# Final batch-norm and residual phase: loads, scaling, adding and storing per channel half instead of per image

A Trainium2 kernel in raw Bass, reviewed for correctness before it was run.

## The reference

~~~python
import numpy as np
import jax
import jax.numpy as jnp
def _softmax(x, axis=-1):
    return jax.nn.softmax(x, axis=axis)
def _gelu(x):
    return jax.nn.gelu(x, approximate=True)
def _silu(x):
    return jax.nn.silu(x)
def _sigmoid(x):
    return jax.nn.sigmoid(x)
def _layernorm(x, axis=-1, eps=1e-05):
    m = jnp.mean(x, axis=axis, keepdims=True)
    v = jnp.var(x, axis=axis, keepdims=True)
    return (x - m) / jnp.sqrt(v + eps)
def _scatter_add(tgt, idx, src, axis=0):
    return tgt.at[idx].add(src)
def _segment_sum(src, seg, n):
    return jax.ops.segment_sum(src, seg, n)
kernel_name = 'mk_conv_seq_d2_conv_nchw512_r2_c64233'
def setup_inputs(seed: int=0):
    np.random.seed(seed)
    _w = jnp.asarray
    def _rec_inputs():
        import jax
        import jax.numpy as jnp
        _gk = jax.random.key(seed)
        x = -9.26e-05 + 0.9999 * jax.random.normal(jax.random.fold_in(_gk, 1), (8, 256, 48, 48), jnp.float32)
        return x
    x = _rec_inputs()
    def _L0_conv_setup():
        import jax, jax.numpy as jnp
        import numpy as np
        HEADS = 8
        def _conv1x1(x, W, b):
            return jnp.einsum('nchw,oc->nohw', x, W) + b[None, :, None, None]
        key = jax.random.key(seed)
        ks = jax.random.split(key, 5)
        n, c, h, w = (8, 256, 48, 48)
        kc, vc = (256, 256)
        s = 0.02
        return {'x': jax.random.normal(ks[0], (n, c, h, w), jnp.float32), 'Wk': jax.random.normal(ks[1], (kc, c), jnp.float32) * s, 'bk': jnp.zeros((kc,), jnp.float32), 'Wq': jax.random.normal(ks[2], (kc, c), jnp.float32) * s, 'bq': jnp.zeros((kc,), jnp.float32), 'Wv': jax.random.normal(ks[3], (vc, c), jnp.float32) * s, 'bv': jnp.zeros((vc,), jnp.float32), 'Wp': jax.random.normal(ks[4], (c, vc), jnp.float32) * s, 'bp': jnp.zeros((c,), jnp.float32)}
    _L0_conv_all = _L0_conv_setup()
    _L0_conv_in = {k: v for k, v in _L0_conv_all.items() if k in ('Wk', 'bk', 'Wq', 'bq', 'Wv', 'bv', 'Wp', 'bp')}
    del _L0_conv_all
    def _L1_conv_setup():
        import jax, jax.numpy as jnp
        import numpy as np
        DIM = 8
        HEADS = 32
        INNER = HEADS * DIM
        CIN = 256
        COUT = 256
        SCALE = 5
        G = 3 * HEADS
        EPS_ATT = 1e-15
        EPS_BN = 1e-05
        def _aggreg(qkv, w_dw, w_pw):
            y = jax.lax.conv_general_dilated(qkv, w_dw, window_strides=(1, 1), padding=[(2, 2), (2, 2)], dimension_numbers=('NCHW', 'OIHW', 'NCHW'), feature_group_count=3 * INNER)
            B, C, H, W = y.shape
            yg = y.reshape(B, G, DIM, H, W)
            out = jnp.einsum('gok,bgkhw->bgohw', w_pw, yg)
            return out.reshape(B, C, H, W)
        def _relu_linear_att(qkv):
            B, C, H, W = qkv.shape
            N = H * W
            qkv = qkv.astype(jnp.float32).reshape(B, -1, 3 * DIM, N)
            q = jax.nn.relu(qkv[:, :, :DIM])
            k = jax.nn.relu(qkv[:, :, DIM:2 * DIM])
            v = qkv[:, :, 2 * DIM:]
            v1 = jnp.concatenate([v, jnp.ones_like(v[:, :, :1])], axis=2)
            vk = jnp.einsum('bhdn,bhen->bhde', v1, k)
            out = jnp.einsum('bhde,bhen->bhdn', vk, q)
            out = out[:, :, :-1] / (out[:, :, -1:] + EPS_ATT)
            return out.reshape(B, -1, H, W)
        key = jax.random.key(seed)
        ks = jax.random.split(key, 7)
        B, H, W = (2, 64, 64)
        x = jax.random.normal(ks[0], (B, CIN, H, W), dtype=jnp.float32)
        w_qkv = jax.random.normal(ks[1], (3 * INNER, CIN), dtype=jnp.float32) * 0.02
        w_dw = jax.random.normal(ks[2], (3 * INNER, 1, SCALE, SCALE), dtype=jnp.float32) * 0.05
        w_pw = jax.random.normal(ks[3], (G, DIM, DIM), dtype=jnp.float32) * 0.1
        w_proj = jax.random.normal(ks[4], (COUT, 2 * INNER), dtype=jnp.float32) * 0.02
        bn_gamma = jnp.ones((COUT,), dtype=jnp.float32)
        bn_beta = jnp.zeros((COUT,), dtype=jnp.float32)
        return {'x': x, 'w_qkv': w_qkv, 'w_dw': w_dw, 'w_pw': w_pw, 'w_proj': w_proj, 'bn_gamma': bn_gamma, 'bn_beta': bn_beta}
    _L1_conv_all = _L1_conv_setup()
    _L1_conv_in = {k: v for k, v in _L1_conv_all.items() if k in ('w_qkv', 'w_dw', 'w_pw', 'w_proj', 'bn_gamma', 'bn_beta')}
    del _L1_conv_all
    return {'x': x, 'L0_conv_Wk': _L0_conv_in['Wk'], 'L0_conv_bk': _L0_conv_in['bk'], 'L0_conv_Wq': _L0_conv_in['Wq'], 'L0_conv_bq': _L0_conv_in['bq'], 'L0_conv_Wv': _L0_conv_in['Wv'], 'L0_conv_bv': _L0_conv_in['bv'], 'L0_conv_Wp': _L0_conv_in['Wp'], 'L0_conv_bp': _L0_conv_in['bp'], 'L1_conv_w_qkv': _L1_conv_in['w_qkv'], 'L1_conv_w_dw': _L1_conv_in['w_dw'], 'L1_conv_w_pw': _L1_conv_in['w_pw'], 'L1_conv_w_proj': _L1_conv_in['w_proj'], 'L1_conv_bn_gamma': _L1_conv_in['bn_gamma'], 'L1_conv_bn_beta': _L1_conv_in['bn_beta']}
def reference(x, L0_conv_Wk, L0_conv_bk, L0_conv_Wq, L0_conv_bq, L0_conv_Wv, L0_conv_bv, L0_conv_Wp, L0_conv_bp, L1_conv_w_qkv, L1_conv_w_dw, L1_conv_w_pw, L1_conv_w_proj, L1_conv_bn_gamma, L1_conv_bn_beta):
    import jax
    import jax.numpy as jnp
    def _L0_conv_ref(x, Wk, bk, Wq, bq, Wv, bv, Wp, bp):
        import jax, jax.numpy as jnp
        import numpy as np
        HEADS = 8
        def _conv1x1(x, W, b):
            return jnp.einsum('nchw,oc->nohw', x, W) + b[None, :, None, None]
        n, c, h, w = x.shape
        kc, vc = (Wk.shape[0], Wv.shape[0])
        hk, hv = (kc // HEADS, vc // HEADS)
        hw = h * w
        keys = _conv1x1(x, Wk, bk).reshape(n, HEADS, hk, hw)
        queries = _conv1x1(x, Wq, bq).reshape(n, HEADS, hk, hw)
        values = _conv1x1(x, Wv, bv).reshape(n, HEADS, hv, hw)
        keyS = jax.nn.softmax(keys, axis=3)
        queryS = jax.nn.softmax(queries, axis=2)
        context = jnp.einsum('nhkp,nhvp->nhkv', keyS, values)
        attended = jnp.einsum('nhkv,nhkp->nhvp', context, queryS)
        aggregated = attended.reshape(n, vc, h, w)
        out = _conv1x1(aggregated, Wp, bp) + x
        return out
    def _L1_conv_ref(x, w_qkv, w_dw, w_pw, w_proj, bn_gamma, bn_beta):
        import jax, jax.numpy as jnp
        import numpy as np
        DIM = 8
        HEADS = 32
        INNER = HEADS * DIM
        CIN = 256
        COUT = 256
        SCALE = 5
        G = 3 * HEADS
        EPS_ATT = 1e-15
        EPS_BN = 1e-05
        def _aggreg(qkv, w_dw, w_pw):
            y = jax.lax.conv_general_dilated(qkv, w_dw, window_strides=(1, 1), padding=[(2, 2), (2, 2)], dimension_numbers=('NCHW', 'OIHW', 'NCHW'), feature_group_count=3 * INNER)
            B, C, H, W = y.shape
            yg = y.reshape(B, G, DIM, H, W)
            out = jnp.einsum('gok,bgkhw->bgohw', w_pw, yg)
            return out.reshape(B, C, H, W)
        def _relu_linear_att(qkv):
            B, C, H, W = qkv.shape
            N = H * W
            qkv = qkv.astype(jnp.float32).reshape(B, -1, 3 * DIM, N)
            q = jax.nn.relu(qkv[:, :, :DIM])
            k = jax.nn.relu(qkv[:, :, DIM:2 * DIM])
            v = qkv[:, :, 2 * DIM:]
            v1 = jnp.concatenate([v, jnp.ones_like(v[:, :, :1])], axis=2)
            vk = jnp.einsum('bhdn,bhen->bhde', v1, k)
            out = jnp.einsum('bhde,bhen->bhdn', vk, q)
            out = out[:, :, :-1] / (out[:, :, -1:] + EPS_ATT)
            return out.reshape(B, -1, H, W)
        residual = x
        qkv = jnp.einsum('oc,bchw->bohw', w_qkv, x)
        qkv_ms = jnp.concatenate([qkv, _aggreg(qkv, w_dw, w_pw)], axis=1)
        out = _relu_linear_att(qkv_ms).astype(qkv_ms.dtype)
        out = jnp.einsum('oc,bchw->bohw', w_proj, out)
        mean = jnp.mean(out, axis=(0, 2, 3), keepdims=True)
        var = jnp.var(out, axis=(0, 2, 3), keepdims=True)
        out = (out - mean) * jax.lax.rsqrt(var + EPS_BN)
        out = out * bn_gamma[None, :, None, None] + bn_beta[None, :, None, None]
        return out + residual
    def _gn(v, G=32, eps=1e-05):
        B_, C_, H_, W_ = v.shape
        g = v.reshape(B_, G, C_ // G, H_, W_)
        m = jnp.mean(g, axis=(2, 3, 4), keepdims=True)
        s = jnp.var(g, axis=(2, 3, 4), keepdims=True)
        return ((g - m) / jnp.sqrt(s + eps)).reshape(v.shape)
    def _ln_c(v, eps=1e-06):
        m = jnp.mean(v, axis=1, keepdims=True)
        s = jnp.var(v, axis=1, keepdims=True)
        return (v - m) / jnp.sqrt(s + eps)
    def _ln_t(v, eps=1e-05):
        m = jnp.mean(v, axis=-1, keepdims=True)
        s = jnp.var(v, axis=-1, keepdims=True)
        return (v - m) / jnp.sqrt(s + eps)
    def _to_tokens(v):
        B_, C_, H_, W_ = v.shape
        return v.reshape(B_, C_, H_ * W_).transpose(0, 2, 1)
    def _from_tokens(t, like):
        B_, C_, H_, W_ = like.shape
        return t.transpose(0, 2, 1).reshape(B_, C_, H_, W_)
    x = _L0_conv_ref(x, L0_conv_Wk, L0_conv_bk, L0_conv_Wq, L0_conv_bq, L0_conv_Wv, L0_conv_bv, L0_conv_Wp, L0_conv_bp)
    x = _L1_conv_ref(x, L1_conv_w_qkv, L1_conv_w_dw, L1_conv_w_pw, L1_conv_w_proj, L1_conv_bn_gamma, L1_conv_bn_beta)
    return x
_drawn_inputs = setup_inputs
def setup_inputs(seed=0):
    import zlib
    import numpy as np
    out = dict(_drawn_inputs(seed))
    spreads = {'L0_conv_bk': (0.0, 0.8),
     'L0_conv_bq': (0.0, 0.8),
     'L0_conv_bv': (0.0, 0.1),
     'L0_conv_bp': (0.0, 0.1),
     'L1_conv_bn_gamma': (1.0, 0.2),
     'L1_conv_bn_beta': (0.0, 0.1)}
    factors = {'L0_conv_Wk': 8.0, 'L0_conv_Wq': 8.0}
    for name, (base, spread) in spreads.items():
        noise = np.random.default_rng([zlib.crc32(name.encode()), seed]).standard_normal(out[name].shape)
        drawn = base * np.exp(spread * noise) if base else spread * noise
        out[name] = jnp.asarray(drawn.astype(out[name].dtype))
    for name, factor in factors.items():
        out[name] = (out[name] * factor).astype(out[name].dtype)
    return out
~~~

## The kernel before

This version passed the check below.

Parts that the change does not touch are left out, as marked.

~~~python
from contextlib import ExitStack
import concourse.bass as bass
from concourse import mybir
from concourse.alu_op_type import AluOpType as ALU
ACT = mybir.ActivationFunctionType
F32 = mybir.dt.float32
F32R = mybir.dt.float32r
AX = mybir.AxisListType
P = 128
NIMG, C, H, W = 8, 256, 48, 48
HW = H * W
CT = C // P
CHUNK = 8 * W
NCH = HW // CHUNK
HEADS0, HD0 = 8, 32
PAIR = 2 * P
NPAIR = HW // PAIR
DIM, SCALE5 = 8, 5
NU = 6
PARTS = (1, 2, 1, 2, 0, 0)
HALVES = (0, 0, 1, 1, 0, 1)
EPS_ATT, EPS_BN = 1e-15, 1e-5
NG = 8
PY, PX = H // 2, W // 4
PLANE = PY * PX
ROW = PX + 1
PADDED = (PY + 1) * ROW
COLUMNS = (2, 3, 0, 1)
NB = 16
HB = NB // 2
KROWS = 3
OUTS = DIM * NG
WINDOW = PY * ROW
HALF = HB * PADDED + ROW
XPART = HW // 4
DT, AG = -(-NG * PADDED // P), HW // (2 * P)
DG = -(-DT // 2)
QPAD = DT * P
REST = 2 * QPAD + 3 * HALF + 2 * HW + HB * PLANE + 2 * (P + 1) - 4 * CT * HW
PRODUCTS = ((0, 0, 0), (0, 1, 0), (2, 0, 1), (2, 1, 1))
SEG = (0, None, DG, 2 * DG)
NTR = 2 * DG
SPIN = HW // 2
SPINS = [[lane // 16 * 16 + 2 * k + lane % 2 for lane in range(32)] for k in range(DIM)]
# ... lines 45 to 55 left out
def cut(array, *shapes):
    pieces, first = [], 0
    for shape in shapes:
        size = 1
        for n in shape:
            size *= n
        names = "abc"[:len(shape)]
        pieces.append(array[:, first:first + size].rearrange(
            f"p ({' '.join(names)}) -> p {' '.join(names)}", **{k: n for k, n in zip(names, shape)}))
        first += size
    return pieces
def phase_l0(nc, dram, sem, ahead, x_out):
    with ExitStack() as ctx:
        def sb(name, shape, dtype=F32):
            return ctx.enter_context(nc.sbuf_tensor(name, shape, dtype))
        def ps(name, shape):
            return ctx.enter_context(nc.psum_tensor(name, shape, F32))
# ... lines 73 to 120 left out
        NW = 6
        PIECES = 4
        PIECE = HW // PIECES
# ... lines 124 to 134 left out
        def _(sp):
# ... lines 136 to 146 left out
            for n in range(NIMG):
# ... lines 148 to 151 left out
                if n == NIMG - 2:
                    sp.wait_ge(x_out[0], 16)
                    sp.dma_start(x1_first[:], dram["x1"][0]).then_inc(x1_in, 16)
                if n:
                    sp.wait_ge(x1_done, pair(n, 0))
                    sp.dma_start(dram["x1"][n - 1], xs[:]).then_inc(x_out[(n - 1) % 2], 16)
                    sp.wait_ge(x_out[(n - 1) % 2], 16 * ((n - 1) // 2 + 1))
                    sp.dma_start(xs[:], dram["x"][n]).then_inc(xs_in, 16)
# ... lines 160 to 162 left out
            sp.wait_ge(x1_done, pair(NIMG, 0))
            sp.dma_start(dram["x1"][NIMG - 1], xs[:]).then_inc(x_out[(NIMG - 1) % 2], 16)
        @block.tensor
        def _(pe):
# ... lines 167 to 301 left out
        def _(act):
# ... lines 303 to 321 left out
            def normalize_gram(n):
                act.wait_ge(rk_ready, n + 1)
                wait_count(act, gT_filled, n)
                for h in range(CT):
                    nc.scalar.activation(gn[:, h], kq[:, slot(n + 1, 1) + h, 0:C], ACT.Copy, scale=rk[:, h:h + 1]).then_inc(gn_ready, 1)
            def copy_gram(n):
                act.wait_ge(gT_filled, n + 1)
# ... lines 329 to 409 left out
        def _(dve):
# ... lines 411 to 431 left out
            def spread_maxima(n):
# ... lines 433 to 437 left out
                for h in range(CT):
                    bias = bkvp[:, 0, h:h + 1]
                    nc.vector.tensor_scalar(kshift[:, h:h + 1], kcol[:, h:h + 1], bias, bias,
                                            ALU.add, ALU.subtract).then_inc(shift_ready, 1)
                dve.wait_ge(shift_ready, CT * (n + 1))
                for h in range(CT):
# ... lines 444 to 448 left out
            def mask_context(n):
                dve.wait_ge(ctx_filled, n + 1)
                wait_count(dve, m_filled, CT * n)
                for h in range(CT):
                    nc.vector.scalar_tensor_tensor(out=ctxm[:, h], in0=ep[:, 1, h * P:(h + 1) * P], scalar=bkvp[:, 1, h:h + 1],
                                                   in1=mask32[:], op0=ALU.add, op1=ALU.mult).then_inc(ctx_masked, 1)
            def merged_low(n):
                for h in range(CT):
                    dve.wait_ge(mthi_ready, CT * n + h + 1)
                    nc.vector.tensor_tensor(mtlo[:, h], kx[:, h, 0:C], mthi[:, h].bitcast(F32), ALU.subtract).then_inc(mtlo_ready, 1)
            def add_q(n, g):
# ... lines 460 to 463 left out
                nc.vector.tensor_tensor(qs[:, n % 2, g].rearrange("p t h d -> p t (h d)"), kq[:, slot(n, g):slot(n, g) + 2, C:2 * C],
                                        bq[:].to_broadcast([P, 2, C]), ALU.add).then_inc(q_added, 1)
            def shift_q(n, g):
                dve.wait_ge(q_added, pair(n, g) + 1)
# ... lines 468 to 471 left out
            def sum_q(n, g):
                dve.wait_ge(q_exp, pair(n, g) + 1)
                nc.vector.tensor_reduce(qsm[:, g % 2], queries(n, g), AX.X, ALU.add).then_inc(q_summed, 1)
                dve.wait_ge(q_summed, pair(n, g) + 1)
                if g == 0:
# ... lines 477 to 483 left out
            def add_x(n, g):
# ... lines 485 to 487 left out
                for m in range(CT):
                    xt = xs[:, m, g * PAIR:(g + 1) * PAIR]
                    last = nc.vector.scalar_tensor_tensor(out=xt, in0=kx[:, g % 2, m * PAIR:(m + 1) * PAIR],
                                                          scalar=bkvp[:, 2, m:m + 1], in1=xt,
                                                          op0=ALU.add, op1=ALU.add)
                last.then_inc(x1_done, 1)
            def outputs(n, nxt):
                for g in range(NPAIR):
# ... lines 496 to 534 left out
def phase_l1(nc, dram, sem, bnst, q, x1, xhi, xlo, work, early, x_again, ahead, x_stored):
    with ExitStack() as ctx:
        def sb(name, shape, dtype=F32):
            return ctx.enter_context(nc.sbuf_tensor(name, shape, dtype))
        def ps(name, shape):
            return ctx.enter_context(nc.psum_tensor(name, shape, F32))
        whi = sb("w1hi", [P, CT, NU, P], F32R)
        wlo = sb("w1lo", [P, CT, NU, P], F32R)
        taps = sb("taps", [P, 2, NB, DIM + KROWS * NG])
        wc = sb("wc", [P, NB, KROWS, DIM, NG])
        spun = sb("spun", [P, 2, SPIN])
        wproj = sb("wproj", [P, 4, C])
# ... lines 547 to 582 left out
        NFIRST, NW = 1, 5
        last_image = NIMG - 1
        NDEN = NCH // 2
        NLAY = 16
        FIRST_TURNS, TURNS = (3, 4, 5, 6), (0, 2, 4, 6)
        X_SPLITS = (1, 3, 4, 6)
        Y_CHUNKS = {1: (0, 1), 2: (2, 3), 3: (4, 5)}
        SPREADS = {(0, 5): range(0, 2), (0, 6): range(2, 5), (0, 7): range(5, 8),
# ... lines 591 to 612 left out
        def y_bank(i, k):
            if i is last_image:
                return pj[:, k % 2]
            return (cv if k % 4 < 2 else tr)[:, k % 2]
        def shares(groups, first, last):
            return [range(groups * max(0, min(c, last) - first) // (last - first),
                          groups * max(0, min(c + 1, last) - first) // (last - first)) for c in range(NG)]
        def unit_at(i, u):
            return (i, u) if u < NU else (i + 1, u - NU)
        block = ctx.enter_context(nc.Block())
        @block.sync
        def _(sp):
# ... lines 625 to 641 left out
            def replica(i, u, h):
# ... lines 643 to 648 left out
                sp.dma_start(rep[:, ring(n, h), 0:size], bass.AP(
                    rows.tensor, rows.offset + h * HB * PADDED, [[NB * PADDED, P // 2], [1, 2], [1, size]])).then_inc(rep_in[ring(n, h)], 16)
            def lay_store(i, u, halves=range(2)):
                for h in halves:
# ... lines 653 to 656 left out
            def lay_load(i, u):
# ... lines 658 to 661 left out
                else:
                    for stored in x_stored:
                        sp.wait_ge(stored, 16 * NIMG // 2)
                    wait_count(sp, y_out, 16 * len(Y_CHUNKS) * i)
                    wait_count(sp, bn_done, 2 * NCH * i)
                for h in range(2):
# ... lines 668 to 696 left out
            def load_x1(i, nxt):
                sp.wait_ge(pj_filled, (i + 1) * (NU * NG))
                sp.dma_start(x1[:], dram["x1"][i + 1 if nxt else i]).then_inc(x_in if nxt else x_again, 16)
            def store_y(at, chunks):
                span = slice(chunks[0] * CHUNK, (chunks[-1] + 1) * CHUNK)
# ... lines 702 to 705 left out
            for i in range(NIMG):
                image(i, i + 1 < NIMG)
            sp.wait_ge(y_out, 16 * len(Y_CHUNKS) * (NIMG - 1))
            sp.wait_ge(cv_filled, NIMG * NU * NG)
            for u in (NU - 2, NU - 1):
# ... lines 711 to 715 left out
            sp.wait_ge(q_copied, 2 * NIMG)
            for n, (y, x, loaded) in enumerate(early):
                if n < len(early) - 1:
                    sp.dma_start(y, dram["y"][n]).then_inc(loaded, 16)
                sp.dma_start(x, dram["x1"][n]).then_inc(loaded, 16)
        @block.tensor
        def _(pe):
# ... lines 723 to 755 left out
            def product(i, p, groups):
                u, source, _ = PRODUCTS[p]
                base = i * NTR + SEG[p]
                last = groups_of(p) - 1
                def step(g):
                    pe.wait_ge(tr_freed, base + g + 1)
# ... lines 762 to 764 left out
                    for t in tiles_of(p, g):
                        mm = nc.tensor.matmul(vk[:, 0:P + 1], kvT[:, g % 2, 0, t, 0:P], kvT[:, g % 2, 1, t, :],
                                              start=(g == 0 and t == 0), stop=(g == last and t == tiles_of(p, g)[-1]))
                    mm.then_inc(vk_step, 1)
                for g in groups:
# ... lines 770 to 784 left out
                    if g >= 1:
                        step(g - 1)
                    if g == last:
                        step(g)
            def turn_product(i, p):
# ... lines 790 to 912 left out
        def _(act):
            act.wait_ge(w_first, 16 * NFIRST)
            nc.scalar.copy(whi[:, :, 0:2], wqkv[:, :, 0:2]).then_inc(w_split, 1)
            def high(i, s):
                act.wait_ge(x_in, 16 * (i + 1))
                nc.scalar.copy(x_part(xhi, s), x_part(x1 if i else x1_first, s)).then_inc(xhi_ready, 1)
            for s in range(4):
                high(0, s)
# ... lines 921 to 956 left out
            def product(i, p, groups):
                base = i * NTR + SEG[p]
                for g in groups:
                    act.wait_ge(tr_filled, base + g + 1)
                    wait_count(act, vk_step, base + (g - 1 if g >= 2 else 0))
                    bank = tr[:, g % 2, :].rearrange("p (x t c) -> p x t c", x=2, t=2)
                    n = len(tiles_of(p, g))
                    if PRODUCTS[p][1] == 0:
                        nc.scalar.activation(kvT[:, g % 2, 0, 0:n, 0:P], bank[:, 0, 0:n], ACT.Relu)
# ... lines 966 to 1044 left out
                round_reciprocals(last_image, d)
            output(last_image, range(NCH))
        @block.gpsimd
        def _(pool):
            nc.gpsimd.memset(rep[:, :, HB * PADDED:], 0.0)
            nc.gpsimd.memset(qpad[:], 0.0).then_inc(zeroed, 1)
            nc.gpsimd.memset(kvT[:, :, 1, :, P:P + 1], 1.0).then_inc(ones_set, 1)
            pool.wait_ge(w_in, 16 * NW)
            def masked(i, p):
                source = PRODUCTS[p][1]
                spread_in = source == 1 and not (i == last_image and p == 3)
                if not spread_in:
                    pool.wait_ge(vk_freed, 2 * i + (p + 1) // 2 + 1)
                    whole, total = vkraw[:, raw_slot(p), 0:P], vkraw[:, raw_slot(p), P:P + 1]
                else:
                    pool.wait_ge(vkd_ready, 2 * i + p // 2 + 1)
                    whole = vkd[:, p // 2, 0:DIM].rearrange("p (x c h) -> p x c h", x=1, h=1).to_broadcast([P, NG, DIM, 2])
                    total = vkd[:, p // 2, DIM:DIM + 1]
                shape = (lambda a: a.rearrange("p (x c h) -> p x c h", x=NG, c=DIM)) if spread_in else (lambda a: a)
                wait_count(pool, sa_filled, 4 * i + p - 1)
                nc.gpsimd.tensor_tensor(shape(vkm[:, p % 2, :]), shape(mask8[:, source]), whole, ALU.mult).then_inc(vkm_ready, 1)
                wait_count(pool, den_filled, NDEN * i)
                nc.gpsimd.tensor_tensor(dsel[:, slot_of(p)].rearrange("p e h -> p (e h)"),
                                        headsel[:, source].rearrange("p e h -> p (e h)"),
                                        total.to_broadcast([P, 64]), ALU.mult).then_inc(dsel_ready, 1)
            def weights(i, u, halves=range(2)):
                for h in halves:
                    blocks = slice(HB * h, HB * h + HB)
                    if h == 0:
                        pool.wait_ge(taps_in[u % 2], 16 * (NU // 2 * i + u // 2 + 1))
                    wait_count(pool, cv_filled, i * (NU * NG) + (u - 1) * NG + 4 * (h + 1))
                    for dy in range(KROWS):
                        op = nc.gpsimd.tensor_tensor(
                            wc[:, blocks, dy],
                            taps[:, u % 2, blocks, 0:DIM].rearrange("p g (c o) -> p g c o", o=1).to_broadcast([P, HB, DIM, NG]),
                            taps[:, u % 2, blocks, DIM + dy * NG:DIM + (dy + 1) * NG].rearrange("p g (c o) -> p g c o", c=1).to_broadcast([P, HB, DIM, NG]),
                            ALU.mult)
                    op.then_inc(wc_ready, 1)
            def attend(i, ds):
                for d in ds:
                    pool.wait_ge(rhi_ready, i * NDEN + d + 1)
                    wait_count(pool, bc_filled, 4 * NCH * i + (8 if d == 2 else 0))
                    nc.gpsimd.tensor_tensor(rlo[:, d % 2, :], rcp[:, (d % 2) * CHUNK:(d % 2 + 1) * CHUNK],
                                            rhi[:, d % 2, :].bitcast(F32), ALU.subtract).then_inc(rlo_ready, 1)
            def low(i, parts):
                for s in parts:
                    pool.wait_ge(xhi_ready, 4 * i + s + 1)
                    nc.gpsimd.tensor_tensor(x_part(xlo, s), x_part(x1, s), x_part(xhi, s).bitcast(F32),
                                            ALU.subtract).then_inc(xlo_front, 1)
            weights(0, 0)
            for i in range(NIMG):
                if i:
                    masked(i - 1, 3)
                weights(i, 1, [0])
                if i:
                    attend(i - 1, [0])
                weights(i, 1, [1])
                if i:
                    attend(i - 1, [1, 2])
                weights(i, 2)
                masked(i, 0)
                weights(i, 3)
                if i:
                    masked(i, 1)
                weights(i, 4)
                if not i:
                    masked(i, 1)
                masked(i, 2)
                if i != last_image:
                    low(i + 1, [0, 1])
                weights(i, 5)
                if i != last_image:
                    weights(i + 1, 0)
            masked(last_image, 3)
            attend(last_image, range(NDEN))
        @block.vector
        def _(dve):
            dve.wait_ge(w_split, 1)
            nc.vector.tensor_tensor(wlo[:, :, 0:2], wqkv[:, :, 0:2], whi[:, :, 0:2].bitcast(F32), ALU.subtract).then_inc(w_split, 1)
            def low(i, parts):
                for s in parts:
                    dve.wait_ge(xhi_ready, 4 * i + s + 1)
                    nc.vector.tensor_tensor(x_part(xlo, s), x_part(x1 if i else x1_first, s), x_part(xhi, s).bitcast(F32),
                                            ALU.subtract).then_inc(xlo_front if s < 2 else xlo_back, 1)
            low(0, range(4))
            dve.wait_ge(w_rest, 1)
            nc.vector.tensor_tensor(wlo[:, :, 2:], wqkv[:, :, 2:], whi[:, :, 2:].bitcast(F32), ALU.subtract).then_inc(w_rest, 1)
            def total(i, p):
                u = PRODUCTS[p][0] + PARTS.index(1)
                for h in range(2):
                    dve.wait_ge(lay_done[u % 2][h], laid_at(i, u))
                wait_count(dve, dsel_ready, 4 * (i - 1) + p + 1)
                nc.vector.tensor_reduce(vkd[:, p // 2, DIM:DIM + 1], kva[:, 0], AX.X, ALU.add)
            def spin(i, p, share):
                first = (2 * i + p // 2) * 16
                kc, vc = kva[:, 0], kva[:, 1]
                if share[0] == 0:
                    for h in range(2):
                        dve.wait_ge(lay_done[(PRODUCTS[p][0] + 1) % 2][h], laid_at(i, PRODUCTS[p][0] + 1))
                def turn(t):
                    piece = slice(t // DIM * SPIN, (t // DIM + 1) * SPIN)
                    wait_count(dve, spun_summed, first + t - 1)
                    nc.vector.stream_shuffle(spun[:, t % 2], vc[:, piece], SPINS[t % DIM]).then_inc(spun_ready, 1)
                def add(t):
                    piece = slice(t // DIM * SPIN, (t // DIM + 1) * SPIN)
                    out = (sums[:, 0] if t < DIM else sums[:, 1])[:, t % DIM:t % DIM + 1]
                    dve.wait_ge(spun_ready, first + t + 1)
                    nc.vector.scalar_tensor_tensor(out=spun[:, t % 2], in0=kc[:, piece], scalar=1.0, in1=spun[:, t % 2],
                                                   op0=ALU.mult, op1=ALU.mult, accum_out=out).then_inc(spun_summed, 1)
                for t in share:
                    if t == 0:
                        turn(0)
                    if t + 1 < 16:
                        turn(t + 1)
                    add(t)
                if share[-1] == 15:
                    dve.wait_ge(spun_summed, first + 16)
                    nc.vector.tensor_tensor(vkd[:, p // 2, 0:DIM], sums[:, 0], sums[:, 1], ALU.add).then_inc(vkd_ready, 1)
            def reciprocals(i, d):
                dve.wait_ge(den_filled, i * NDEN + d + 1)
                wait_count(dve, rlo_ready, i * NDEN + (1 if d == 2 else 0))
                r = rcp[:, (d % 2) * CHUNK:(d % 2 + 1) * CHUNK]
                nc.vector.tensor_scalar(r, ao[:, 0:CHUNK], EPS_ATT, None, ALU.add).then_inc(den_freed, 1)
                dve.wait_ge(den_freed, i * NDEN + d + 1)
                nc.vector.reciprocal(r, r).then_inc(r_ready, 1)
            def normalize(i, ks):
                for k in ks:
                    c, j = k // 4, k % 4
                    dve.wait_ge(bc_filled, 4 * NCH * i + k + 1)
                    qc = q[:, j, c * CHUNK:(c + 1) * CHUNK]
                    nc.vector.tensor_tensor(qc, qc, bc_bank(i, k)[:, :CHUNK], ALU.mult).then_inc(bc_freed, 1)
            def statistics(i, chunks):
                for c in chunks:
                    for m in range(CT):
                        dve.wait_ge(y_freed, 2 * NCH * i + 2 * c + m + 1)
                        nc.vector.bn_stats(bnst_at(i, m, c), q[:, 2 + m, c * CHUNK:(c + 1) * CHUNK]).then_inc(bn_done, 1)
            def bnst_at(i, m, c):
                if isinstance(i, int):
                    return bnst[:, m, i, c, :]
                return bnst[:, m, bass.ds(i, 1), c, :].rearrange("p o s -> p (o s)")
            def image(i, prev):
                if prev:
                    for d in range(NDEN):
                        reciprocals(i - 1, d)
                    normalize(i - 1, range(12))
                if prev:
                    normalize(i - 1, range(12, 4 * NCH))
                total(i, 1)
                spin(i, 1, range(0, 6))
                if prev:
                    statistics(i - 1, Y_CHUNKS[1])
                spin(i, 1, range(6, 10))
                spin(i, 1, range(10, 16))
                if prev:
                    statistics(i - 1, Y_CHUNKS[2])
                if i != last_image:
                    total(i, 3)
                if prev:
                    statistics(i - 1, Y_CHUNKS[3])
                if i != last_image:
                    spin(i, 3, range(0, 3))
                    low(i + 1, [2])
                    spin(i, 3, range(3, 4))
                    low(i + 1, [3])
                    spin(i, 3, range(4, 16))
            image(0, False)
            for i in range(1, NIMG):
                image(i, True)
            reciprocals(last_image, 0)
            reciprocals(last_image, 1)
            normalize(last_image, range(8))
            reciprocals(last_image, 2)
            for c in range(NCH):
                if c + 2 < NCH:
                    normalize(last_image, range(4 * c + 8, 4 * c + 12))
                statistics(last_image, [c])
def phase_out(nc, dram, sem, bnst, q, x1, early, x_again):
    with ExitStack() as ctx:
        def sb(name, shape):
            return ctx.enter_context(nc.sbuf_tensor(name, shape, F32))
        sb("early_x", [P, 2, CT, HW])
        gb = sb("gb", [P, 2, CT])
        agg = sb("agg", [P, CT, 2])
        ve = sb("ve", [P, CT])
        rt = sb("rt", [P, CT])
        r0 = sb("r0", [P, CT])
        t0 = sb("t0", [P, CT])
        sc = sb("sc", [P, CT])
        sh = sb("sh", [P, CT])
        g_in, stat, root, load0, scaled, summed, store0, store1, store2, store3, store4 = (
            sem(f"out_{n}") for n in
            "g_in stat root load0 scaled summed store0 store1 store2 store3 store4".split())
        buffers = ((q[:, 2:4, :], x1[:], load0), *early)
        store = (store0, store1, store2, store3, store4)
        NB = len(buffers)
        order = (NIMG - 1, *range(NIMG - 1))
        block = ctx.enter_context(nc.Block())
        @block.sync
        def _(sp):
            sp.dma_start(gb[:], dram["gb"]).then_inc(g_in, 16)
            for k in range(len(early), NIMG):
                y, x, loaded = buffers[k % NB]
                if k >= NB:
                    sp.wait_ge(store[k % NB], 16 * (k // NB))
                sp.dma_start(y, dram["y"][order[k]]).then_inc(loaded, 16)
                if k > len(early):
                    sp.dma_start(x, dram["x1"][order[k]]).then_inc(loaded, 16)
        @block.scalar
        def _(act):
            def store_out(k):
                act.wait_ge(summed, k + 1)
                act.dma_start(dram["out"][order[k]], buffers[k % NB][0]).then_inc(store[k % NB], 16)
            act.wait_ge(stat, CT + 1)
            nc.scalar.activation(rt[:], ve[:], ACT.Sqrt).then_inc(root, 1)
            act.wait_ge(stat, CT + 9)
            for k in range(NIMG):
                y, _, loaded = buffers[k % NB]
                if k:
                    act.wait_ge(loaded, 32 * (k // NB + (1 if k % NB else 0)))
                for m in range(CT):
                    last = nc.scalar.activation(y[:, m], y[:, m], ACT.Identity, bias=sh[:, m:m + 1], scale=sc[:, m:m + 1])
                last.then_inc(scaled, 1)
                if k:
                    store_out(k - 1)
            store_out(NIMG - 1)
            for r in range(NB):
                act.wait_ge(store[r], 16 * len(range(r, NIMG, NB)))
        @block.vector
        def _(dve):
            done = [0]
            def step(op):
                done[0] += 1
                op.then_inc(stat, 1)
                dve.wait_ge(stat, done[0])
            for m in range(CT):
                step(nc.vector.bn_aggr(agg[:, m], bnst[:, m].rearrange("p i c s -> p (i c s)")))
            step(nc.vector.tensor_scalar(ve[:], agg[:, :, 1], EPS_BN, None, ALU.add))
            dve.wait_ge(root, 1)
            dve.wait_ge(g_in, 16)
            step(nc.vector.reciprocal(r0[:], rt[:]))
            step(nc.vector.tensor_tensor(t0[:], r0[:], r0[:], ALU.mult))
            step(nc.vector.tensor_tensor(t0[:], t0[:], ve[:], ALU.mult))
            step(nc.vector.tensor_scalar(t0[:], t0[:], -0.5, 1.5, ALU.mult, ALU.add))
            step(nc.vector.tensor_tensor(r0[:], r0[:], t0[:], ALU.mult))
            step(nc.vector.tensor_tensor(sc[:], r0[:], gb[:, 0], ALU.mult))
            step(nc.vector.tensor_tensor(t0[:], agg[:, :, 0], sc[:], ALU.mult))
            nc.vector.tensor_tensor(sh[:], gb[:, 1], t0[:], ALU.subtract).then_inc(stat, 1)
            for k in range(NIMG):
                y, x, _ = buffers[k % NB]
                dve.wait_ge(scaled, k + 1)
                if k == 0:
                    dve.wait_ge(x_again, 16)
                nc.vector.tensor_tensor(y, y, x, ALU.add).then_inc(summed, 1)
def build(nc, dram):
    with ExitStack() as ctx:
        def sem(name):
            return ctx.enter_context(nc.semaphore(name))
        bnst = ctx.enter_context(nc.sbuf_tensor("bnst", [P, CT, NIMG, NCH, 6], F32))
        first = -(-nc.sbuf_base // 32) * 32
        x1_first = nc.alloc_sbuf_tensor_at("x1_first", [P, CT, HW], F32, offset=first + 2 * CT * HW * 4)
        wqkv = nc.alloc_sbuf_tensor_at("wqkv1", [P, CT, NU, P], F32, offset=nc.sbuf_top - CT * NU * P * 4)
        ahead = (x1_first, wqkv, sem("l1_x_in"), sem("l1_w_first"))
        x_stored = (sem("l0_x_out0"), sem("l0_x_out1"))
        phase_l0(nc, dram, sem, ahead, x_stored)
        q = ctx.enter_context(nc.sbuf_tensor("q", [P, 4, HW], F32))
        x1 = ctx.enter_context(nc.sbuf_tensor("x1", [P, CT, HW], F32))
        xlo = nc.alloc_sbuf_tensor_at("x1lo", [P, CT, HW], F32R, offset=nc.sbuf_base - CT * HW * 4)
        y_third = nc.alloc_sbuf_tensor_at("y_third", [P, CT, HW], F32, offset=nc.sbuf_base)
        xhi = ctx.enter_context(nc.sbuf_tensor("x1hi", [P, CT, HW], F32R))
        work = ctx.enter_context(nc.sbuf_tensor("work", [P, 4 * CT * HW + REST + 2 * CHUNK], F32))
        x_again = sem("out_x_again")
        parts = cut(work, *[(CT, HW)] * 4)
        xb = nc.alloc_sbuf_tensor_at("xb", [P, 2, CT, HW], F32, offset=-(-nc.sbuf_base // 32) * 32)
        early = ((parts[0], parts[1], sem("out_load1")), (parts[2], parts[3], sem("out_load2")),
                 (y_third[:], xb[:, 0], sem("out_load3")), (q[:, 0:2, :], xb[:, 1], sem("out_load4")))
        phase_l1(nc, dram, sem, bnst, q, x1, xhi, xlo, work, early, x_again, ahead, x_stored)
        phase_out(nc, dram, sem, bnst, q, x1, early, x_again)
def layouts(inputs):
    import numpy as np
    a = {n: np.ascontiguousarray(v) for n, v in inputs.items()}
    def columns(v, parts):
        return v.reshape(parts, P).T
    out = {}
    x = a["x"].reshape(NIMG, CT, P, PY, 2, PX, 4)[..., list(COLUMNS)]
    out["x"] = x.transpose(0, 2, 1, 4, 6, 3, 5).reshape(NIMG, P, CT, HW)
    wkqv = np.concatenate([a["L0_conv_Wk"].T, a["L0_conv_Wq"].T, a["L0_conv_Wv"].T], 1)
    out["wkqv"] = wkqv.reshape(CT, P, 3 * C).transpose(1, 0, 2)
    out["wp"] = a["L0_conv_Wp"].T.reshape(CT, P, C).transpose(1, 0, 2)
    out["xT"] = out["x"].reshape(NIMG, P, CT, HW // P, P).transpose(0, 4, 3, 2, 1).reshape(NIMG, P, HW // P, C)
    out["bq"] = np.broadcast_to(a["L0_conv_bq"], (P, 1, C))
    out["bkvp"] = np.stack([columns(a[f"L0_conv_b{k}"], CT) for k in "kvp"], 1)
    rows = np.array([[3 * DIM * h + DIM * PARTS[u] + d for h in range(16 * HALVES[u], 16 * HALVES[u] + 16)
                      for d in range(DIM)] for u in range(NU)])
    by_dim = rows.reshape(NU, NB, DIM).transpose(0, 2, 1).reshape(NU, P)
    wq = a["L1_conv_w_qkv"][by_dim]
    out["wqkv"] = wq.transpose(2, 0, 1).reshape(CT, P, NU, P).transpose(1, 0, 2, 3)
    pw = a["L1_conv_w_pw"][rows[:, ::DIM] // DIM]
    pwe = np.broadcast_to(pw.transpose(3, 0, 1, 2)[:, None], (NG, DIM, 2, NU, NB, DIM)).reshape(P, NU, NB, DIM)
    dw = a["L1_conv_w_dw"].reshape(-1, SCALE5, SCALE5)[rows].reshape(NU, NB, DIM, SCALE5, SCALE5)
    dwe = np.zeros((2, DIM, 2, 4, NU, NB, KROWS, 2, 4), dw.dtype)
    for s in range(2):
        for ry in range(2):
            for xi in range(4):
                for k in range(KROWS):
                    for r in range(2):
                        for xo in range(4):
                            dy, dx = 2 * k + ry - r, 4 * s + xi - COLUMNS[xo]
                            if 0 <= dy < SCALE5 and 0 <= dx < SCALE5:
                                dwe[s, :, ry, xi, :, :, k, r, xo] = dw[:, :, :, dy, dx].transpose(2, 0, 1)
    dwe = dwe.transpose(2, 3, 1, 0, 4, 5, 6, 7, 8).reshape(P, NU, NB, KROWS * NG)
    out["taps"] = np.concatenate([pwe, dwe], 3).transpose(1, 0, 2, 3)
    out["gb"] = np.stack([columns(a["L1_conv_bn_gamma"], CT), columns(a["L1_conv_bn_beta"], CT)], 1)
    k = np.arange(P)
    out["ident"] = np.eye(P, dtype=np.float32)
    out["mask32"] = (k[:, None] // HD0 == k[None] // HD0).astype(np.float32)
    group = np.stack([k % NB, 8 * (k % 2) + 2 * (k // 32) + k // 16 % 2])
    place = DIM * group + np.stack([k // NB, k // 2 % DIM])
    wproj = a["L1_conv_w_proj"].T.reshape(2, 2, P, C)
    out["wproj"] = np.stack([wproj[s, h, place[s]] for s in range(2) for h in range(2)], 1)
    out["mask8"] = (group.T[:, :, None] == group[None]).astype(np.float32)
    out["headsel"] = (group.T[:, :, None, None] + NB * np.arange(2)[:, None] == np.arange(32)).astype(np.float32)
    j = np.arange(4)
    row, half = k[:, None, None, None], NB * np.arange(2)[None, :, None, None]
    out["spread"] = ((row // 32 == j[None, None, :, None]) & (row % 32 == half + group[j // 2])).astype(np.float32)
    return {n: np.ascontiguousarray(v) for n, v in out.items()}
def kernel(**inputs):
    import numpy as _np
    import concourse.bacc as _bacc
    from concourse.bass_utils import run_bass_kernel_spmd as _run
    nc = _bacc.Bacc("TRN2", target_bir_lowering=False, num_devices=1, dynamic_dma_scratch_size=256)
    arrays, dram = {}, {}
    for name, a in layouts(inputs).items():
        arrays[f"in_{name}"] = a
        dram[name] = nc.dram_tensor(f"in_{name}", a.shape, mybir.dt.from_np(a.dtype), kind="ExternalInput").ap()
    for name in ("x1", "y"):
        dram[name] = nc.dram_tensor(f"scratch_{name}", (NIMG, P, CT, HW), F32).ap()
    dram["padded"] = nc.dram_tensor("scratch_padded", (2, NG, P, PADDED), F32).ap()
    dram["phases"] = nc.dram_tensor("scratch_phases", (2, NG, P, PLANE), F32).ap()
    dram["out"] = nc.dram_tensor("out_0", (NIMG, P, CT, HW), F32, kind="ExternalOutput").ap()
    build(nc, dram)
    r = _run(nc, [arrays], core_ids=[0])
    got = r.results[0]["out_0"]
    got = got.reshape(NIMG, P, CT, 2, 4, PY, PX)[:, :, :, :, [COLUMNS.index(k) for k in range(4)]]
    return _np.ascontiguousarray(got.transpose(0, 2, 1, 5, 3, 6, 4)).reshape(NIMG, C, H, W)
~~~

## The change

The output phase scales each stored image by the batch-norm factors, adds the residual and writes the result. It cycles eight images through five buffers. The change splits each image into its two channel tiles, so that ScalarE, VectorE, the output stores and the refills of reused buffers hand over halves. A refill of half a buffer can then start once that half has been stored, which shortens the pipeline at the end of the kernel.

~~~diff
--- before.py
+++ after.py
@@ -1241,35 +1241,38 @@
         block = ctx.enter_context(nc.Block())
         @block.sync
         def _(sp):
             sp.dma_start(gb[:], dram["gb"]).then_inc(g_in, 16)
-            for k in range(len(early), NIMG):
+            sp.dma_start(buffers[NB - 1][0], dram["y"][order[NB - 1]]).then_inc(buffers[NB - 1][2], 16)
+            for k in range(NB, NIMG):
                 y, x, loaded = buffers[k % NB]
-                if k >= NB:
-                    sp.wait_ge(store[k % NB], 16 * (k // NB))
-                sp.dma_start(y, dram["y"][order[k]]).then_inc(loaded, 16)
-                if k > len(early):
-                    sp.dma_start(x, dram["x1"][order[k]]).then_inc(loaded, 16)
+                for m in range(CT):
+                    sp.wait_ge(store[k % NB], 16 * (CT * (k // NB - 1) + m + 1))
+                    sp.dma_start(y[:, m], dram["y"][order[k]][:, m]).then_inc(loaded, 16)
+                    sp.dma_start(x[:, m], dram["x1"][order[k]][:, m]).then_inc(loaded, 16)
         @block.scalar
         def _(act):
-            def store_out(k):
-                act.wait_ge(summed, k + 1)
-                act.dma_start(dram["out"][order[k]], buffers[k % NB][0]).then_inc(store[k % NB], 16)
+            def store_out(k, m):
+                act.wait_ge(summed, CT * k + m + 1)
+                act.dma_start(dram["out"][order[k]][:, m], buffers[k % NB][0][:, m]).then_inc(store[k % NB], 16)
             act.wait_ge(stat, CT + 1)
             nc.scalar.activation(rt[:], ve[:], ACT.Sqrt).then_inc(root, 1)
             act.wait_ge(stat, CT + 9)
             for k in range(NIMG):
                 y, _, loaded = buffers[k % NB]
-                if k:
-                    act.wait_ge(loaded, 32 * (k // NB + (1 if k % NB else 0)))
                 for m in range(CT):
-                    last = nc.scalar.activation(y[:, m], y[:, m], ACT.Identity, bias=sh[:, m:m + 1], scale=sc[:, m:m + 1])
-                last.then_inc(scaled, 1)
-                if k:
-                    store_out(k - 1)
-            store_out(NIMG - 1)
+                    if k >= NB:
+                        act.wait_ge(loaded, 32 * (CT * (k // NB - 1) + m + 1 + (1 if k % NB else 0)))
+                    elif k and m == 0:
+                        act.wait_ge(loaded, 32)
+                    nc.scalar.activation(y[:, m], y[:, m], ACT.Identity, bias=sh[:, m:m + 1], scale=sc[:, m:m + 1]).then_inc(scaled, 1)
+                    if m:
+                        store_out(k, m - 1)
+                    elif k:
+                        store_out(k - 1, CT - 1)
+            store_out(NIMG - 1, CT - 1)
             for r in range(NB):
-                act.wait_ge(store[r], 16 * len(range(r, NIMG, NB)))
+                act.wait_ge(store[r], 16 * CT * len(range(r, NIMG, NB)))
         @block.vector
         def _(dve):
             done = [0]
             def step(op):
@@ -1290,12 +1293,13 @@
             step(nc.vector.tensor_tensor(t0[:], agg[:, :, 0], sc[:], ALU.mult))
             nc.vector.tensor_tensor(sh[:], gb[:, 1], t0[:], ALU.subtract).then_inc(stat, 1)
             for k in range(NIMG):
                 y, x, _ = buffers[k % NB]
-                dve.wait_ge(scaled, k + 1)
                 if k == 0:
                     dve.wait_ge(x_again, 16)
-                nc.vector.tensor_tensor(y, y, x, ALU.add).then_inc(summed, 1)
+                for m in range(CT):
+                    dve.wait_ge(scaled, CT * k + m + 1)
+                    nc.vector.tensor_tensor(y[:, m], y[:, m], x[:, m], ALU.add).then_inc(summed, 1)
 def build(nc, dram):
     with ExitStack() as ctx:
         def sem(name):
             return ctx.enter_context(nc.semaphore(name))
~~~

## The check

The check is the build for the chip, then a run in the instruction-level simulator with its race detector on. The run must end, and the outputs must be finite and agree with the reference within bounds. The ways it can end:

A. it passes
B. a data race: two accesses to the same memory (SBUF, PSUM or DRAM) that nothing orders, a PSUM bank conflict among them
C. a semaphore race: a wait that different increments can meet, or an increment or clear that is not ordered with a wait and can change what the wait sees
D. deadlock or hang: instructions wait on each other for ever, whether the build finds the cycle, the simulator stops, or the run times out
E. NaN or inf turns up in an output or on the way
F. wrong values: finite, but they differ from the reference by more than the check allows
G. a read of memory that was never written or still holds another tile's data, or an access out of bounds
H. the build refuses the kernel: no space, an operand or instruction that the hardware rules do not allow, or a check of the builder such as low-precision accumulation
I. the chip stops the program with an error

## The review, before the run

**Setup.** `CT` is 2, `NB` is 5 and `order` is (7, 0, …, 6). Images k = 0..4 use buffers 0..4 once. Images k = 5, 6, 7 reuse buffers 0, 1, 2.

**Store semaphores, the riskiest part.** ScalarE's queue issues `store_out(k, 0)` and `store_out(k, 1)`, and both add 16 to the same `store[k % NB]`. SP waits with `sp.wait_ge(store[k % NB], 16 * (CT * (k // NB - 1) + m + 1))`. For k = 5 that is 16, then 32, on `store[0]`.

The wait for 16 is meant to say that half 0 has left the buffer. Between the two stores ScalarE waits for `loaded` of image 1, runs one activation and waits for `summed` to reach 2. None of these waits for the first store to complete, so both stores can be in flight together.

The Trainium skill's page "DMA: Bandwidth & Descriptors" says that completion is not FIFO per issuing engine. It also says that two in-flight DMAs sharing a semaphore can meet an intermediate threshold between them. So 16 can be made of increments from half 1, and SP then overwrites `y[:, 0]` while half 0's store may still read it. The old code had one store per buffer use, so its wait for 16 had a single possible source.

**Load semaphores, same pattern.** SP issues y0, x0, y1, x1 for one image, all onto one `loaded`. Before the second pair it waits only for `store` to reach 32, not for the first pair to land. ScalarE waits for 32 and then 64 on buffer 0 (64 and 96 on buffers 1 and 2). On buffer 0 the value 32 can be y0 + y1 with x0 still missing. DVE's read of `x[:, 0]` is ordered only through this wait and `scaled`. The old wait took the total of everything issued so far, which is unambiguous.

The waits on `w_in`, `y_out` and the old `loaded` in the surrounding code all ask for the total issued. Buffers and ring slots have their own semaphores. The new intermediate thresholds break that habit.

**Counts, all consistent.**
- `scaled`: one per (k, m), 16 in all; DVE waits for `CT * k + m + 1`.
- `summed`: the same, from in-order DVE instructions; `store_out` waits for `CT * k + m + 1`.
- `loaded`, k = 1..4: 32 in total, awaited once at m = 0. Buffer 4 gets x in phase L1 and y from the new first line, with `order[4]` = 3 matching `dram["x1"][3]`.
- Final waits: buffers 0..2 reach 64 and buffers 3..4 reach 32, equal to `16 * CT * len(...)`. These are totals, so they are safe.

**Deadlock.** ScalarE at k = 5 needs loads that need only the stores of image 0, issued by k = 1. The delayed `store_out(k - 1, CT - 1)` follows the first activation of k, but no load it waits for depends on that store. There is no cycle.

**Other ordering.** DVE waits for `x_again` before image 0. Each add follows its own activation, and each store follows its own add. Image 5's stores depend on the refill, so they cannot disturb SP's earlier waits on `store[0]`.

**Shapes and space.** `y[:, m]`, `x[:, m]` and `dram[...][order[k]][:, m]` are all [128, 2304] with partitions in dim 0. There is no new allocation. `dram["y"]` and `dram["x1"]` are indexed as before.

**Numerics.** The arithmetic per element is unchanged, and the activation was already split by m. Nominal timing would probably give correct numbers, so the fault is one for the race detector.

**Least trust:** SP's first wait, `store[0]` at 16, then ScalarE's wait for 32 on `load0`. The main doubt is whether the detector treats DMAs of one queue as completing in order. A report as a memory race on the half being refilled is the lesser alternative.

A 15%, B 8%, C 72%, D 1%, E 0.5%, F 1%, G 1%, H 1%, I 0.5%.
Forecast: C.

## The result

The version failed with a semaphore race.

~~~text
SemaphoreRace: SP (I-22017) waits for semaphore $218 out_store0 >= 16, which can be met by Activation (I-22042) (incremented it to 16) and also by Activation (I-22046) (incremented it to 32): on hardware the wait may pass after either.
~~~

## The repair

A later version passed the same check. Against the failing version:

~~~diff
--- before.py
+++ after.py
@@ -1225,59 +1225,60 @@
         sb("early_x", [P, 2, CT, HW])
         gb = sb("gb", [P, 2, CT])
         agg = sb("agg", [P, CT, 2])
         ve = sb("ve", [P, CT])
         rt = sb("rt", [P, CT])
         r0 = sb("r0", [P, CT])
         t0 = sb("t0", [P, CT])
         sc = sb("sc", [P, CT])
         sh = sb("sh", [P, CT])
-        g_in, stat, root, load0, scaled, summed, store0, store1, store2, store3, store4 = (
+        g_in, stat, root, load0, scaled, summed = (
             sem(f"out_{n}") for n in
-            "g_in stat root load0 scaled summed store0 store1 store2 store3 store4".split())
+            "g_in stat root load0 scaled summed".split())
         buffers = ((q[:, 2:4, :], x1[:], load0), *early)
-        store = (store0, store1, store2, store3, store4)
         NB = len(buffers)
+        store = [[sem(f"out_store{r}{m}") for m in range(CT)] for r in range(NB)]
+        again = [[sem(f"out_again{r}{m}") for m in range(CT)] for r in range(NIMG - NB)]
         order = (NIMG - 1, *range(NIMG - 1))
         block = ctx.enter_context(nc.Block())
         @block.sync
         def _(sp):
             sp.dma_start(gb[:], dram["gb"]).then_inc(g_in, 16)
             sp.dma_start(buffers[NB - 1][0], dram["y"][order[NB - 1]]).then_inc(buffers[NB - 1][2], 16)
             for k in range(NB, NIMG):
-                y, x, loaded = buffers[k % NB]
+                y, x, _ = buffers[k % NB]
                 for m in range(CT):
-                    sp.wait_ge(store[k % NB], 16 * (CT * (k // NB - 1) + m + 1))
-                    sp.dma_start(y[:, m], dram["y"][order[k]][:, m]).then_inc(loaded, 16)
-                    sp.dma_start(x[:, m], dram["x1"][order[k]][:, m]).then_inc(loaded, 16)
+                    sp.wait_ge(store[k % NB][m], 16 * (k // NB))
+                    sp.dma_start(y[:, m], dram["y"][order[k]][:, m]).then_inc(again[k % NB][m], 16)
+                    sp.dma_start(x[:, m], dram["x1"][order[k]][:, m]).then_inc(again[k % NB][m], 16)
         @block.scalar
         def _(act):
             def store_out(k, m):
                 act.wait_ge(summed, CT * k + m + 1)
-                act.dma_start(dram["out"][order[k]][:, m], buffers[k % NB][0][:, m]).then_inc(store[k % NB], 16)
+                act.dma_start(dram["out"][order[k]][:, m], buffers[k % NB][0][:, m]).then_inc(store[k % NB][m], 16)
             act.wait_ge(stat, CT + 1)
             nc.scalar.activation(rt[:], ve[:], ACT.Sqrt).then_inc(root, 1)
             act.wait_ge(stat, CT + 9)
             for k in range(NIMG):
                 y, _, loaded = buffers[k % NB]
                 for m in range(CT):
                     if k >= NB:
-                        act.wait_ge(loaded, 32 * (CT * (k // NB - 1) + m + 1 + (1 if k % NB else 0)))
+                        store_out(k if m else k - 1, CT - 1 - m)
+                        act.wait_ge(again[k % NB][m], 32 * (k // NB))
                     elif k and m == 0:
                         act.wait_ge(loaded, 32)
                     nc.scalar.activation(y[:, m], y[:, m], ACT.Identity, bias=sh[:, m:m + 1], scale=sc[:, m:m + 1]).then_inc(scaled, 1)
-                    if m:
-                        store_out(k, m - 1)
-                    elif k:
-                        store_out(k - 1, CT - 1)
+                    if k < NB and (k or m):
+                        store_out(k if m else k - 1, CT - 1 - m)
             store_out(NIMG - 1, CT - 1)
             for r in range(NB):
-                act.wait_ge(store[r], 16 * CT * len(range(r, NIMG, NB)))
+                for m in range(CT):
+                    act.wait_ge(store[r][m], 16 * len(range(r, NIMG, NB)))
         @block.vector
         def _(dve):
             done = [0]
             def step(op):
                 done[0] += 1
                 op.then_inc(stat, 1)
                 dve.wait_ge(stat, done[0])
             for m in range(CT):
                 step(nc.vector.bn_aggr(agg[:, m], bnst[:, m].rearrange("p i c s -> p (i c s)")))
~~~

## Which parts matter

Each of these was run through the same check:

- the repair without its part at lines 1264 to 1264 (from `act.wait_ge(loaded, 32 * (CT * (k // NB - 1) + m + 1 + (1 if k % NB el`) of the failing version: deadlocked ("DeadlockException: Deadlock detected! / simulate(): machine quiescent with 17 timeline(s) still parked — deadlock: /   core 0 I-22072: parked on SemWait { wait: SyncWait { sync_type: semaphore, id: 215, ant_name: Some("out_load0"), wait_mode: sem_ge_imm, wait_value: Some(32), wait_reg: None }, receive_overhead_ns: 8 }")

## Why

**The fault.** Image k = 0 uses buffer 0, and the change stores it in two halves. Both stores come from one line: `act.dma_start(dram["out"][order[k]][:, m], buffers[k % NB][0][:, m]).then_inc(store[k % NB], 16)`. Both therefore add 16 to `store[0]`, which is `out_store0`.

In ScalarE's code order, `store_out(0, 0)` follows the activation of (k = 0, m = 1). `store_out(0, 1)` follows the activation of (k = 1, m = 0). Between them stand a wait on the `loaded` semaphore of image 1, that activation, and `act.wait_ge(summed, CT * k + m + 1)` with the value 2. None of these waits for the first store to finish, so both can be in flight.

SP's refill of the first half asks for an intermediate value: `sp.wait_ge(store[k % NB], 16 * (CT * (k // NB - 1) + m + 1))`. At k = 5, m = 0 this is 16 * (2 * 0 + 0 + 1) = 16. Two increments of 16 can be outstanding, and nothing fixes which one supplies the 16.

That is the message: the wait for `out_store0 >= 16` can be met by the DMA that took it to 16 and by the one that took it to 32. The stores of image 5 add to `store[0]` too, but they need the refill that stands behind this wait, so the two named are those of image 0. The version before had one store per use of a buffer, and its wait for 16 had one possible source.

**What removes it.** The repair gives each buffer and half its own semaphore, `store = [[sem(f"out_store{r}{m}") ...`. The store increments `store[k % NB][m]`, and SP waits with `sp.wait_ge(store[k % NB][m], 16 * (k // NB))`.

For `store[0][0]`, the wait at k = 5 is for 16, and only `store_out(0, 0)` can have been issued by then, because `store_out(5, 0)` depends on the refill. The wait now means that this half has left the buffer. This cures the ordering rather than hiding the report. The final waits, `16 * len(range(r, NIMG, NB))` per half, are the matching totals: 32 for buffers 0 to 2 and 16 for buffers 3 and 4.

**The load side.** The failing version put y0, x0, y1 and x1 of a refill on one `loaded`, and ScalarE waited for 32 and then 64 on buffer 0. That has the same shape. The tool named only the store, so no run shows whether this would have been reported.

The repair moves the refills to `again[k % NB][m]`, where each wait for 32 is the total of one y and one x. Repairing only the stores was not run.

**The run without line 1264.** That run kept the old `act.wait_ge(loaded, ...)`, while SP's refills increment `again`. The part at line 1264 also holds the repair's `store_out` call for k >= NB, so that run lacked those stores too; no store increments `load0`. In code order the waiter is ScalarE at k = 5, m = 0, which asks `load0` for 32. There is no holder, because no line shown increments `load0` any longer, neither before nor after the wait. The message names `out_load0` with 32.

This shows that the wait and its increments must move together. It does not show that the load split was needed against the race.

**What is unrelated.** For k >= NB the repair also issues the previous half's store before the `again` wait. Its partner is the condition `k < NB and (k or m)`. By the code this concerns when stores are issued. Refills need only stores of images 0 to 2, which are issued earlier in either order. Omitting the reordering alone was not run.

## On a chip

It can do harm on a chip. The Trainium skill's page "DMA: Bandwidth & Descriptors" reports that when two DMAs in flight share a semaphore, a threshold can be reached before the earlier one has finished, because early engine completions of the later one fill the count. SP could then overwrite half 0 of buffer 0 while its store still reads it and damage the output of image `order[0]` = 7; how often is not shown.

## The review in hindsight

The review forecast C and named the reported wait. The deciding step was looking between the two stores on ScalarE's queue: "None of these waits for the first store to complete, so both stores can be in flight together." It then set the intermediate 16 against two sources. Its main doubt, whether the detector takes one queue's DMAs as completing in order, is settled by the message, which names both increments.

One example is loose. It says that on buffer 0 "the value 32 can be y0 + y1 with x0 still missing". All four loads are 128-partition transfers on SP's queue. By the DMA page they use the same 16 engines, and an engine's semaphore write lands only after its earlier writes. All of y1's increments would therefore imply that x0 had landed. The hazard is a mixture: 8 engines posting for all four loads also make 32, while the other 8 have posted nothing. The conclusion drawn from the example still holds by the same rule.

## What to carry to other kernels

When one DMA is split into pieces so that a consumer can start on the first piece, look at every semaphore the pieces share. A wait for less than the total of what may be in flight does not say which piece is done. Give each piece its own semaphore, or wait for the total of everything that can have been issued on the shared one before the wait passes; in either case check that no later use of the same semaphore can be in flight before the counted increments have landed. Move each wait together with its increments: the run that moved the increments to `again` and left a wait on `out_load0` deadlocked.
